# A change to a kernel

A Trainium2 kernel in raw Bass. Each change is traced through the code before it is run; then its result is given, and at the end why.

## The inputs

From the reference program:

~~~python
kernel_name = 'mk_decoder_postln_d2_seqx_r8_5cd9e2'
~~~

The reference program's inputs, by name, type and shape:

~~~text
x: float32 [32, 64, 128]
ctx_1024: float32 [32, 64, 128]
L0_attn_ln1_g: float32 [128]
L0_attn_ln1_b: float32 [128]
L0_attn_ln2_g: float32 [128]
L0_attn_ln2_b: float32 [128]
L0_attn_W1: float32 [128, 512]
L0_attn_b1: float32 [512]
L0_attn_W2: float32 [512, 128]
L0_attn_b2: float32 [128]
L0_xattn_Wq: float32 [128, 128]
L0_xattn_bq: float32 [128]
L0_xattn_Wk: float32 [128, 128]
L0_xattn_bk: float32 [128]
L0_xattn_Wv: float32 [128, 128]
L0_xattn_bv: float32 [128]
L0_xattn_Wo: float32 [128, 128]
L0_xattn_bo: float32 [128]
L0_ffn_wg: float32 [128, 8]
L0_ffn_w1: float32 [8, 128, 512]
L0_ffn_b1: float32 [8, 512]
L0_ffn_w2: float32 [8, 512, 128]
L0_ffn_b2: float32 [8, 128]
L1_attn_W_write: float32 [128, 128]
L1_attn_W_read: float32 [128, 128]
L1_attn_decay: float32 []
L1_attn_log_alpha: float32 []
L1_xattn_w: float32 [128]
L1_xattn_u: float32 [128]
L1_ffn_attention_mask: float32 [4, 1, 512, 512]
L1_ffn_position_ids: int32 [4, 512]
L1_ffn_router_w: float32 [128, 1]
L1_ffn_router_b: float32 [1]
L1_ffn_wq: float32 [128, 128]
L1_ffn_wk: float32 [128, 128]
L1_ffn_wv: float32 [128, 128]
L1_ffn_wo: float32 [128, 128]
L1_ffn_w1: float32 [128, 512]
L1_ffn_w2: float32 [512, 128]
L1_ffn_ln1: float32 [128]
L1_ffn_ln2: float32 [128]
~~~

## The kernel

This version passes the check below. Parts that the changes do not touch are left out, as marked.

~~~python
from contextlib import ExitStack
import numpy as np
import concourse.bass as bass
from concourse import mybir
F32 = mybir.dt.float32
BF16 = mybir.dt.bfloat16
I32 = mybir.dt.int32
ALU = mybir.AluOpType
ACT = mybir.ActivationFunctionType
AX = mybir.AxisListType.X
B, S, D = 32, 64, 128
T = B * S
P = 128
NT = T // P
NQ = NT // 4
H, HD = 16, 8
F = 512
FC = F // P
E, TOPK = 8, 2
CAP = TOPK * ((T + E - 1) // E)
CT = CAP // P
LN_EPS = 1e-5
RMS_EPS = 1e-6
NEG = -1e30
KEEP = int(0.125 * S)
NSEL = KEEP - 1
BPS = P // KEEP
NS = B // BPS
BT = NT // NS
VW = 2 * (HD + 1)
def constants():
# ... lines 32 to 52 left out
    c["row_index"] = np.tile(p[None, :], (P, 1))
    c["decay_steps"] = np.maximum(p[None, :] - 1 - p[:, None], 0)
    c["causal"] = same & (p[None, :] > p[:, None]) & (pos[:, None] > 0)
    c["steps"] = np.tile(np.maximum(k - 1.0, 0.0)[None], (P, 8))
    c["carry"] = np.tile((k > 0)[None], (P, 8))
# ... lines 58 to 67 left out
    at, cols = {}, []
# ... lines 69 to 73 left out
        at[name] = (n, a.shape[1])
# ... lines 75 to 78 left out
def build(nc, io):
    with ExitStack() as ctx:
# ... lines 81 to 84 left out
        x_tok = sb("x_tok", [NT, D])
        x_side = sb("x_side", [NT, D])
        work = sb("work", [NT, D])
        xT0 = sb("xT0", [T + 1])
        xT = xT0[:, 1:T + 1]
        ctxT = sb("ctxT", [T])
        q_diag = sb("q_diag", [NT, 2, P])
        k_comp = sb("k_comp", [NT, 2, S])
        v_pair = sb("v_pair", [B, H // 2, VW])
        k_heads = sb("k_heads", [2, 2, 8, S])
        probs = sb("probs", [2, H * S])
        probsT = sb("probsT", [2, H * S])
# ... lines 97 to 102 left out
        stats = sb("stats", [NT, 6])
        mv = sb("mv", [NT, 2])
# ... lines 105 to 111 left out
        rows = sb("rows", [8, D])
# ... lines 113 to 120 left out
        mw1 = sb("mw1", [E, F])
        mw2 = sb("mw2", [E, FC, D])
# ... lines 123 to 127 left out
        wcomb = sb("wcomb", [4 * P])
        decay = sb("decay", [P])
        seq_mask = sb("seq_mask", [3, P])
        pos_i = sb("pos_i", [NT], I32)
        w_pos = sb("w_pos", [2, NT])
        fqkv = sb("fqkv", [3 * D])
        wqkv = sb("wqkv", [3 * D])
        fwo = sb("fwo", [D])
        fw1 = sb("fw1", [F])
        fw2 = sb("fw2", [FC, D])
        slot_x0 = sb("slot_x0", [NS, D])
        slot_x = sb("slot_x", [NS, D])
        slot_wp = sb("slot_wp", [2 * NS])
        slot_mask = sb("slot_mask", [NS, S])
# ... lines 142 to 158 left out
        def fetched(k, t):
            return x_side[:, t] if k == 0 else k_comp[:, t].rearrange("p g s -> p (g s)")
        with_b2 = routing[:, :].rearrange("p (t d) -> p t d", d=D)
        def route(name, n):
            return routing[:, ROUTE[name]:ROUTE[name] + n]
        def sel(t):
            return mw1[:, t // 4, (t % 4) * P:(t % 4 + 1) * P]
        def selT(t):
            return mw1[:, 4 + t // 4, (t % 4) * P:(t % 4 + 1) * P]
        def rope_z(g, which, half):
# ... lines 169 to 175 stand in the diff
            return hT[:, q % 2, i]
        def con_at(name):
            a, n = CONST_AT[name]
            return con[:, a:a + n]
        ident = con_at("ident")
        COL = {"bq": 0, "bk": 2, "b1": 4, "u": 8, "w": 9, "ln1": 10, "ln2": 11, "router": 12, "decay": 13,
               "log_alpha": 14, "router_b": 15, "half_alpha": 16, "log_gamma": 17, "ed": 18, "eg": 19, "t": 20, "t2": 21, "t3": 22, "bq_scaled": 23}
        def col(name, n=1):
            return cols[:, COL[name]:COL[name] + n]
        bank = ctx.enter_context(nc.psum_tensor("bank", [P, 8, 512], F32))
# ... lines 186 to 199 left out
        def names(stage, *what):
            return {n: sem(f"{stage}_{n}") for n in what}
        class Chain:
            def __init__(self, eng, s):
                self.eng, self.s, self.n = eng, s, 0
            def mark(self, ins):
                self.n += 1
                ins.then_inc(self.s, 1)
                return self.n
            def wait(self, n):
                self.eng.wait_ge(self.s, n)
            def __call__(self, ins):
                self.wait(self.mark(ins))
        def end_stage(eng, n):
            eng.drain().then_inc(stage_end, 1)
            eng.wait_ge(stage_end, 4 * n)
        ATT = ("spread", "scores", "shifted", "exp", "transposed", "evacuated", "weighted", "taken", "seeded", "max", "pad")
        att = {s: names(s, *(ATT if s == "cross" else ATT[:-2])) for s in ("self", "cross", "slots")}
# ... lines 218 to 225 stand in the diff
        s_kv, s_q, s_v_free, s_k_free, s_q_free = (sem(n) for n in ("s_kv", "s_q", "s_v_free", "s_k_free", "s_q_free"))
        s_oT, s_oTs, s_wo = sem("s_oT"), sem("s_oTs"), sem("s_wo")
        s_r = names("route", "logits", "chosen", "ranks", "gap", "exp", "slots", "hot", "found")
        s_moe = names("experts", "zeroed", "stored", "turned", "xT", "out")
# ... lines 230 to 237 stand in the diff
        def head_view(ap):
            return ap.rearrange("p (h k) -> p h k", k=S)
        def o_view(i):
            return bank[:, 6 + i % 2, 0:H * (HD + 1)].rearrange("p (h e) -> p h e", e=HD + 1)
        def att_spread(pool, s, n, before=None, after=None):
            hm = con_at("head_of_row")[:, None, :, None].to_broadcast([P, 2, 8, S])
            for i in range(n):
                if before:
                    before(i)
                if i >= 2:
                    pool.wait_ge(s["scores"], i - 1)
# ... lines 249 to 252 left out
        def att_pe(pe, s, n, mask_lhs, mask_of, seed, have_q=None, have_v=None):
            def scores(i):
# ... lines 255 to 266 left out
                last.then_inc(s["scores"], 1)
            def turn(i):
                pe.wait_ge(s["exp"], i + 1)
# ... lines 270 to 275 left out
            def weigh(i):
                if have_v:
                    have_v(i)
                pe.wait_ge(s["evacuated"], i + 1)
                if i >= 2:
                    pe.wait_ge(s["taken"], i - 1)
                for b in (0, 1):
                    for hp in range(H // 2):
                        at = hp * P + b * S
                        last = nc.tensor.matmul(bank[b * S:(b + 1) * S, 6 + i % 2, hp * VW:(hp + 1) * VW],
                                                probsT[:, i % 2, at:at + S], v_pair[:, 2 * i + b, hp],
                                                start=True, stop=True)
                last.then_inc(s["weighted"], 1)
# ... lines 289 to 318 left out
        def att_dve(dve, s, n, pad, link, also=None):
            def step(i, j):
# ... lines 321 to 354 left out
                if j is not None:
                    link.wait(have_r)
                    nc.vector.tensor_tensor(work[:, j].rearrange("p (h d) -> p h d", d=HD), o_view(j)[:, :, 0:HD],
                                            r[:, :, None].to_broadcast([P, H, HD]), ALU.mult).then_inc(s["taken"], 1)
            for i in range(n + 3):
                step(i if i < n else None, i - 3 if i >= 3 else None)
        def ln_stats(s, t):
            def f(link):
                link(nc.vector.bn_stats(stats[:, t], work[:, t]))
                nc.vector.bn_aggr(mv[:, t], stats[:, t]).then_inc(s["stats"], 1)
            return f
        def ln_apply(dve, s, t, out):
            dve.wait_ge(s["rstd"], s["quads"] + t // 4 + 1)
            return nc.vector.tensor_scalar(out, work[:, t], mv[:, t, 0:1], rstd[:, t:t + 1], ALU.subtract, ALU.mult)
        def ln_dve(dve, s, link, head, tail, lag=8):
            summed, told = {}, {}
            for t in range(NT + lag):
                if t < NT:
                    summed[t] = link.mark(head(t))
                if 1 <= t <= NT:
                    link.wait(summed[t - 1])
                    told[t - 1] = link.mark(nc.vector.bn_stats(stats[:, t - 1], work[:, t - 1]))
                if 2 <= t <= NT + 1:
                    link.wait(told[t - 2])
                    nc.vector.bn_aggr(mv[:, t - 2], stats[:, t - 2]).then_inc(s["stats"], 1)
                if t >= lag:
                    tail(t - lag)
        def rstd_of(pool, s, q, link, eps=LN_EPS):
            t = 4 * q
            pool.wait_ge(s["stats"], s["tiles"] + t + 4)
            link(nc.gpsimd.tensor_scalar(var_e[:, t:t + 4], mv[:, t:t + 4, 1], eps, None, ALU.add))
            nc.gpsimd.tensor_tensor(rstd[:, t:t + 4], var_e[:, t:t + 4], neg_half[:, t:t + 4], ALU.pow).then_inc(s["rstd"], 1)
        def ln_pool(pool, s, link, eps=LN_EPS):
# ... lines 388 to 396 stand in the diff
                last = nc.tensor.transpose(bank[:, bk, j * P:(j + 1) * P], src[:, t], ident)
# ... lines 398 to 404 stand in the diff
                 (mw2[:, :, :, :], "mw2"), (mb1[:, :, :], "mb1"), (mb2[:, :, :], "mb2"),
                 (wcomb[:, 0:2 * P], "w_read_write"), (seq_mask[:, :, :], "seq_mask"), (pos_i[:, :], "pos"),
                 (fqkv[:, :], "fqkv"), (fwo[:, :], "L1_ffn_wo"), (fw1[:, :], "L1_ffn_w1"), (fw2[:, :, :], "fw2"))
        N_W = len(LOADS) + 1
        AHEAD = 4
        CON_FIRST = sum(CONST_AT["head_of_row"])
        @block.sync
        def _(sp):
            sp.dma_start(con[:, 0:CON_FIRST], io["const"][:, 0:CON_FIRST]).then_inc(s_con, 16)
            for q in range(NQ):
                sp.dma_start(k_comp[:, 4 * q:4 * q + 4], io["k_self"][:, 4 * q:4 * q + 4]).then_inc(s_k_in[q], 16)
                sp.dma_start(v_rows[:, 512 * q:512 * (q + 1)], io["v_self"][:, 512 * q:512 * (q + 1)]).then_inc(s_v_in[q], 16)
            sp.dma_start(x_tok[:, :, :], io["x"]).then_inc(s_x, 16)
# ... lines 418 to 421 left out
            sp.dma_start(choice_rows[0:TOPK * T, :].rearrange("(n p) d -> p n d", p=P),
                         hT[:, 0, 0, None, 0:D].to_broadcast([P, TOPK * NT, D])).then_inc(s_moe["zeroed"], 16)
            sp.wait_ge(s_w, 16 * N_W)
            sp.wait_ge(s_x, 16)
            for q in range(NQ):
                sp.wait_ge(ln["ln4"]["y"], ln["ln4"]["tiles"] + 4 * q + 4)
                sp.dma_start(token_rows[q * 512:(q + 1) * 512, :].rearrange("(n p) d -> p n d", p=P),
                             x_tok[:, 4 * q:4 * q + 4]).then_inc(s_moe["stored"], 16)
# ... lines 430 to 432 left out
            for q in range(NQ):
                for k, dst in ((0, x_side[:, 4 * q:4 * q + 4]), (1, k_comp[:, 4 * q:4 * q + 4].rearrange("p t g s -> p t (g s)"))):
                    at = k * T + q * 512
                    sp.dma_start(dst, choice_rows[at:at + 512, :].rearrange("(n p) d -> p n d", p=P)).then_inc(s_fetch[q], 16)
            for q in range(NQ):
                sp.wait_ge(ln["ln8"]["y"], ln["ln8"]["tiles"] + 4 * q + 4)
# ... lines 439 to 442 left out
        def _(pool):
            link = Chain(pool, s_pool)
            tt, ts = nc.gpsimd.tensor_tensor, nc.gpsimd.tensor_scalar
# ... lines 446 to 476 left out
            for q in range(NQ):
                pool.wait_ge(ln["ln3"]["y"], ln["ln3"]["tiles"] + 4 * q + 4)
# ... lines 479 to 492 left out
            pool.wait_ge(s_r["slots"], 1)
            for e in range(AHEAD):
                fetch(e)
            for e in range(E):
                pool.wait_ge(s_moe["out"], e + 1)
                for j in range(CT):
                    at = e * CT + j
                    nc.gpsimd.indirect_dma_start(
                        out=choice_rows[:, :], out_offset=bass.IndirectOffsetOnAxis(ap=place[:, 1, at:at + 1], axis=0),
# ... lines 502 to 518 stand in the diff
                tt(slot_s[:, 4:6], slot_s[:, 2:4], neg_half[:, 0:2], ALU.pow).then_inc(s_slot["rms"], 1)
            rms(1)
            pool.wait_ge(s_slot["keys"], 1)
            att_spread(pool, att["slots"], NS)
            rms(2)
            ln_pool(pool, ln["ln8"], link)
            end_stage(pool, 1)
        @block.tensor
        def _(pe):
            mm, tr = nc.tensor.matmul, nc.tensor.transpose
            def cols4(bk, j, n=P):
                return bank[:, bk, j * n:(j + 1) * n]
# ... lines 531 to 535 left out
            pe.wait_ge(att["self"]["taken"], NT)
            pe.wait_ge(s_w, 16 * N_W)
            for q in range(NQ + 1):
                if q < NQ:
                    ln_pe(pe, ln["ln1"], q, x_side)
                    pe.wait_ge(ln["ln1"]["yT_out"], q + 1)
# ... lines 542 to 563 left out
            def keys_values(q):
# ... lines 565 to 568 left out
                for j in range(8):
                    at = (8 * q + j) * S
# ... lines 571 to 606 left out
                        pe.wait_ge(ln["ln4"]["stats"], ln["ln4"]["tiles"] + 4 * (u - 1))
# ... lines 608 to 627 left out
            last.then_inc(s_r["found"], 1)
            tr(bank[:, 3, 0:P], wcomb[:, P:2 * P], ident).then_inc(s_lin["w"], 1)
            pe.wait_ge(s_lin["w_sb"], 1)
            mm(bank[:, 2, 0:P], wcomb[:, 0:P], wcomb[:, 2 * P:3 * P], start=True, stop=True).then_inc(s_lin["w"], 1)
            pe.wait_ge(s_lin["w_sb"], 2)
            def turn_in(e):
                pe.wait_ge(s_moe_in[e], 16 * CT)
                if e >= 2:
                    pe.wait_ge(s_moe["xT"], e - 1)
# ... lines 637 to 640 left out
            for e in range(E + 1):
                if e < E:
                    pe.wait_ge(s_moe["xT"], e + 1)
                    for f in range(FC):
                        if e >= 1:
                            pe.wait_ge(s_mhT, FC * (e - 1) + f + 1)
                        mm(bank[:, f], mw1[:, e, f * P:(f + 1) * P], probs[:, e % 2, 0:512], start=True, stop=True)                            .then_inc(s_mh, 1)
                if e == 0:
                    turn_in(1)
                if e >= 1:
# ... lines 651 to 653 left out
                        pe.wait_ge(s_moe["out"], v - 1)
                    for j in range(4):
                        for f in range(FC):
                            last = mm(cols4(4 + v % 2, j), hT[:, v % 2, f, j * P:(j + 1) * P], mw2[:, v, f],
                                      start=f == 0, stop=f == FC - 1)
# ... lines 659 to 741 stand in the diff
                    last = tr(cols4(bk, j), sel(4 * q + j), ident)
                last.then_inc(s_sel["turned"], 1)
            pe.wait_ge(s_slot["hn"], 1)
            pe.wait_ge(s_sel["selT"], NQ)
            for g in range(NS):
# ... lines 747 to 765 left out
            pe.wait_ge(att["slots"]["taken"], NS)
# ... lines 767 to 783 left out
            for g in range(NS):
                for f in range(FC):
                    at = 1024 + f * 256 + g * P
# ... lines 787 to 796 left out
        def _(act):
            link = Chain(act, s_act)
            A, cp = nc.scalar.activation, nc.scalar.copy
# ... lines 800 to 833 left out
            for q in range(NQ):
                if q < NQ:
                    act.wait_ge(s_oT, q + 1)
                    if q >= 2:
                        act.wait_ge(s_wo, 4 * (q - 1))
                    cp(probsT[:, q % 2, 0:512], bank[:, q % 2]).then_inc(s_oTs, 1)
            for q in range(NQ):
                ln_act(act, ln["ln4"], q)
            act.wait_ge(s_r["gap"], 1)
# ... lines 843 to 848 stand in the diff
            A(decay[:, :], con_at("decay_steps"), ACT.Exp, scale=col("log_gamma")).then_inc(s_lin["consts"], 1)
            act.wait_ge(s_lin["w"], 1)
            cp(wcomb[:, 2 * P:3 * P], bank[:, 3, 0:P]).then_inc(s_lin["w_sb"], 1)
            act.wait_ge(s_lin["w"], 2)
            cp(wcomb[:, 3 * P:4 * P], bank[:, 2, 0:P]).then_inc(s_lin["w_sb"], 1)
            def input_out(e):
# ... lines 855 to 857 left out
                cp(probs[:, e % 2, 0:512], bank[:, 6 + e % 2]).then_inc(s_moe["xT"], 1)
            input_out(0)
            for e in range(E):
                if e >= 2:
                    act.wait_ge(s_mo, e - 1)
                for f in range(FC):
                    act.wait_ge(s_mh, FC * e + f + 1)
# ... lines 865 to 906 stand in the diff
            cp(hT_flat[:, 256:512], bank[:, 0, 0:256]).then_inc(s_slot["act"], 1)
            act.wait_ge(s_slot["pe"], 2)
            cp(hT_flat[:, 512:768].rearrange("p (g n) -> p g n", g=NS), bank[:, 1:3, 2 * D:3 * D]).then_inc(s_slot["act"], 1)
            act.wait_ge(s_slot["pe"], 3)
            cp(q_diag[:, 0:NS].rearrange("p t g n -> p (t g n)"), bank[:, 3])
            cp(k_comp[:, 0:NS].rearrange("p t g n -> p (t g n)"), bank[:, 4, 0:256]).then_inc(s_slot["keys"], 1)
            att_act(act, att["slots"], NS, False, None)
            act.wait_ge(s_slot["pe"], 4)
            cp(hT_flat[:, 0:256], bank[:, 7, 0:256]).then_inc(s_slot["act"], 1)
            act.wait_ge(s_slot["pe"], 6)
            cp(hT_flat[:, 256:512], bank[:, 0, 0:256]).then_inc(s_slot["act"], 1)
            act.wait_ge(s_slot["pe"], 7)
            A(hT_flat[:, 1024:2048], bank[:, 1:3, :].rearrange("p a n -> p (a n)"), ACT.Gelu_apprx_tanh).then_inc(s_slot["act"], 1)
            end_stage(act, 1)
        @block.vector
        def _(dve):
            link = Chain(dve, s_dve)
            tt, ts, stt, cp = nc.vector.tensor_tensor, nc.vector.tensor_scalar, nc.vector.scalar_tensor_tensor, nc.vector.tensor_copy
            dve.wait_ge(s_con, 16)
            cp(ident_bf[:, :], ident).then_inc(s_setup, 1)
            a = CONST_AT["band"][0]
            cp(mask_bf[:, :, :].rearrange("p a n -> p (a n)"), con[:, a:a + 2 * S]).then_inc(s_setup, 1)
# ... lines 929 to 942 left out
            s1, summed, told, centred = ln["ln1"], {}, {}, {}
# ... lines 944 to 976 left out
            def told_quad(s, q, summed):
                tiles = range(4 * q, 4 * q + 4)
# ... lines 979 to 985 left out
            def sum_quad(q):
                tiles = range(4 * q, 4 * q + 4)
# ... lines 988 to 993 left out
            def second_norm(q, centred):
                tiles = range(4 * q, 4 * q + 4)
# ... lines 996 to 1024 left out
            def head(t):
                dve.wait_ge(s_wo, 4 * (t // 4) + 4)
                dve.wait_ge(s_side, NQ + t // 4 + 1)
                return tt(work[:, t], bank[:, 2 + (t // 4) % 2, (t % 4) * P:(t % 4 + 1) * P], x_side[:, t], ALU.add)
            def tail(t):
                ln_apply(dve, ln["ln4"], t, x_tok[:, t]).then_inc(ln["ln4"]["y"], 1)
# ... lines 1031 to 1058 left out
            tot, run, at = route("tot", 256), route("run", 256), route("at", 256)
# ... lines 1060 to 1068 left out
            rank, valid = route("eq", n), route("logits", n)
# ... lines 1070 to 1079 left out
            told = inside[:, 3:5].rearrange("p a (n j c) -> p (a n) j c", j=CT, c=2)
            link(ts(told[:, :, :, 0], by_tile(1), con_at("row"), None, ALU.mult))
            link(tt(told[:, :, :, 1], by_tile(1), con_at("tile_from_1")[:, :, None].to_broadcast([P, n, CT]), ALU.mult))
            link.wait(have_row)
            for c in range(n // 8):
# ... lines 1085 to 1089 left out
                last.then_inc(s_r["hot"], 1)
# ... lines 1091 to 1094 left out
            dve.wait_ge(s_r["found"], 1)
# ... lines 1096 to 1098 left out
            link(stt(own, a, 0.0, con_at("spare"), ALU.is_lt, ALU.mult))
            link(tt(late, late, a, ALU.add))
            link(ts(place[:, 0], late, 0.0, None, ALU.max))
            tt(place[:, 1], own, a, ALU.add).then_inc(s_r["slots"], 1)
            dve.wait_ge(s_lin["consts"], 1)
            link(ts(col("half_alpha"), col("t3"), 0.5, None, ALU.mult))
# ... lines 1105 to 1201 stand in the diff
                    last = stt(scrap(g + 4 * (src is slot_x)), src[:, g], 1.0, src[:, g], ALU.mult, ALU.mult,
                               accum_out=slot_s[:, g:g + 1])
                last.then_inc(s_slot["squares"], 1)
            def scaled(src, n):
                dve.wait_ge(s_slot["rms"], n)
# ... lines 1207 to 1215 stand in the diff
            for g in range(NS):
                link(ts(ang[:, g], con_at("inv_freq"), slot_wp[:, 2 * g + 1:2 * g + 2], None, ALU.mult))
            link(ts(k, ang, float(1 / (2 * np.pi)), 12582912.0, ALU.mult, ALU.add))
            link(ts(k, k, -12582912.0, None, ALU.add))
            link(stt(ang, k, -6.28125, ang, ALU.mult, ALU.add))
# ... lines 1221 to 1223 left out
            ts(k, k, -1.0, float(np.pi / 2), ALU.mult, ALU.add).then_inc(s_slot["angle"], 1)
# ... lines 1225 to 1260 left out
            def head(t):
                dve.wait_ge(s_sel["back"], t // 4 + 1)
                return stt(work[:, t], x_tok[:, t], ge[:, t:t + 1], bank[:, 4 + t // 4, (t % 4) * P:(t % 4 + 1) * P], ALU.mult, ALU.add)
            def tail(t):
                ln_apply(dve, s, t, x_tok[:, t]).then_inc(s["y"], 1)
            ln_dve(dve, s, link, head, tail)
            end_stage(dve, 1)
def lay_out(i):
# ... lines 1269 to 1276 left out
    a["rows"] = np.tile(np.stack([f(n) for n in ("L0_attn_ln1_g", "L0_attn_ln1_b", "L0_attn_ln2_g", "L0_attn_ln2_b",
# ... lines 1278 to 1316 left out
~~~

## The check

Each version is built for the chip and then run in the instruction-level simulator with its race detector on. The run must end, and the outputs must be finite and agree with the reference within bounds. A version can fail by a data race, a semaphore race, a deadlock, NaN or inf, wrong values, a read of memory that it has not written, or a refusal by the build. The simulator fills memory that was never written with NaN and refuses most reads of bytes that still belong to an earlier tile.

## Change 1, to the kernel above

~~~diff
--- before.py
+++ after.py
@@ -169,7 +169,12 @@
             at = 3072 + g * 512 + which * 256 + half * P
             return hT_flat[:, at:at + P]
         def scrap(i):
-            return probsT[:, :, :].rearrange("p a n -> p (a n)")[:, i * P:(i + 1) * P]
+            return mw2[:, i // 4, i % 4]
+        k_flat = k_heads[:, :, :, :, :].rearrange("p a g h k -> p (a g h k)")
+        def masked(q):
+            return k_flat[:, (q % 2) * 512:(q % 2 + 1) * 512]
+        def values_sb(q):
+            return k_flat[:, 1024 + (q % 2) * 512:1024 + (q % 2 + 1) * 512]
         def seqs(ap):
             return ap.rearrange("p (b s) -> p b s", s=S)
         def rec_b(q, i):
@@ -218,8 +223,11 @@
         LNS = ("stats", "rstd", "y", "yT", "yT_out")
         norm_sems = names("norm", *LNS)
         ln = {s: {**norm_sems, "tiles": NT * i, "quads": NQ * i}
-              for i, s in enumerate(("ln1", "ln3", "ln4", "ln5", "ln6", "ln7", "ln8"))}
+              for i, s in enumerate(("ln1", "ln3", "ln4", "ln5", "ln8"))}
         ln["ln2"] = {**names("norm2", "stats", "rstd"), "tiles": 0, "quads": 0}
+        for s in ("ln6", "ln7"):
+            ln[s] = {**names(s, *LNS), "tiles": 0, "quads": 0}
+        ln["ln5"]["banks"], ln["ln6"]["banks"], ln["ln7"]["banks"] = (3,), (4,), (5,)
         s_h, s_hT, s_o = (sem(n) for n in ("ffn_h", "ffn_hT", "ffn_out"))
         s_mh, s_mhT, s_mo = (sem(n) for n in ("moe_h", "moe_hT", "moe_out"))
         s_side = sem("s_side")
@@ -230,8 +238,8 @@
         s_moe_in = [sem(f"moe_in{e}") for e in range(E)]
         s_moe_st = [sem(f"moe_placed{i}") for i in (0, 1)]
         s_fetch = [sem(f"moe_fetched{i}") for i in range(4)]
-        s_lin = names("lin", "w", "w_sb", "consts", "one_plus", "scores", "masked", "v", "v_sb", "read", "taken")
-        s_rec = names("rec", "ready", "rates", "exp", "ekv", "sum", "tok", "taken")
+        s_lin = names("lin", "w", "w_sb", "consts", "one_plus", "scores", "masked", "v", "v_sb", "read", "taken", "gated", "added")
+        s_rec = names("rec", "ready", "rates", "exp", "ekv", "sum", "tok", "taken", "scan")
         s_sel = names("sel", "weights", "wcol", "rows", "ranked", "sel", "half", "half_sb", "gathered", "turned", "selT", "back")
         s_slot = names("slot", "squares", "rms", "hn", "pe", "act", "angle", "trig", "rope", "keys", "values")
         block = ctx.enter_context(nc.Block())
@@ -388,9 +396,10 @@
             for q in range(NQ):
                 rstd_of(pool, s, q, link, eps)
         def ln_pe(pe, s, quad, src):
-            bk = 6 + quad % 2
-            if s["quads"] + quad >= 2:
-                pe.wait_ge(s["yT_out"], s["quads"] + quad - 1)
+            banks = s.get("banks", (6, 7))
+            bk = banks[quad % len(banks)]
+            if s["quads"] + quad >= len(banks):
+                pe.wait_ge(s["yT_out"], s["quads"] + quad + 1 - len(banks))
             for j in range(4):
                 t = 4 * quad + j
                 pe.wait_ge(s["y"], s["tiles"] + t + 1)
@@ -398,7 +407,8 @@
             last.then_inc(s["yT"], 1)
         def ln_act(act, s, quad):
             act.wait_ge(s["yT"], s["quads"] + quad + 1)
-            nc.scalar.copy(xT[:, quad * 512:(quad + 1) * 512], bank[:, 6 + quad % 2, :]).then_inc(s["yT_out"], 1)
+            banks = s.get("banks", (6, 7))
+            nc.scalar.copy(xT[:, quad * 512:(quad + 1) * 512], bank[:, banks[quad % len(banks)], :]).then_inc(s["yT_out"], 1)
         LOADS = ((rows[:, :, :], "rows"), (cols[:, 0:16], "cols"), (aw1[:, :], "L0_attn_W1"),
                  (aw2[:, :, :], "L0_attn_W2"), (wq[:, :], "wq"), (wk[:, :], "wk"), (wv[:, :], "wv"),
                  (wo[:, :], "wo"), (wg[:, :], "L0_ffn_wg"), (ctxT[:, :], "ctxT"), (mw1[:, :, :], "mw1"),
@@ -502,17 +512,27 @@
                         in_=expert_y(e)[:, j], in_offset=None).then_inc(s_moe_st[e % 2], 16)
                 if e + AHEAD < E:
                     fetch(e + AHEAD)
-            ln_pool(pool, ln["ln5"], link)
-            ln_pool(pool, ln["ln6"], link, LN_EPS / 4)
-            for q in range(NQ):
-                if q >= 2:
-                    pool.wait_ge(s_rec["sum"], q - 1)
-                pool.wait_ge(s_rec["exp"], q + 1)
-                tt(seqs(rec_b(q, 1))[:, :, 2:S], seqs(rec_b(q, 0))[:, :, 1:S - 1],
-                   seqs(ctxT[:, q * 512:(q + 1) * 512])[:, :, 1:S - 1], ALU.mult).then_inc(s_rec["ekv"], 1)
-                if q >= 1:
-                    rstd_of(pool, ln["ln7"], q - 1, link)
-            rstd_of(pool, ln["ln7"], NQ - 1, link)
+            def add_first(q):
+                pool.wait_ge(s_lin["gated"], q + 1)
+                side = x_side[:, 4 * q:4 * q + 4]
+                tt(side, side, x_tok[:, 4 * q:4 * q + 4], ALU.add).then_inc(s_lin["added"], 1)
+            add_first(0)
+            for w in range(NQ + 2):
+                if w < NQ:
+                    rstd_of(pool, ln["ln5"], w, link)
+                if w + 1 < NQ:
+                    add_first(w + 1)
+                q = w - 1
+                if 0 <= q < NQ:
+                    rstd_of(pool, ln["ln6"], q, link, LN_EPS / 4)
+                if w >= 2:
+                    rstd_of(pool, ln["ln7"], w - 2, link)
+                if 0 <= q < NQ:
+                    if q >= 2:
+                        pool.wait_ge(s_rec["sum"], q - 1)
+                    pool.wait_ge(s_rec["exp"], q + 1)
+                    tt(seqs(rec_b(q, 1))[:, :, 2:S], seqs(rec_b(q, 0))[:, :, 1:S - 1],
+                       seqs(ctxT[:, q * 512:(q + 1) * 512])[:, :, 1:S - 1], ALU.mult).then_inc(s_rec["ekv"], 1)
             def rms(n):
                 pool.wait_ge(s_slot["squares"], n)
                 link(ts(slot_s[:, 2:4], slot_s[:, 0:2], 1.0 / D, RMS_EPS, ALU.mult, ALU.add))
@@ -659,83 +679,83 @@
                         if j == 2 and e + 1 < E:
                             turn_in(e + 1)
                     last.then_inc(s_mo, 1)
-            for q in range(NQ):
-                ln_pe(pe, ln["ln5"], q, x_tok)
-            for q in range(NQ + 2):
+            for w in range(NQ + 3):
+                q = w - 3
+                if q >= 0:
+                    pe.wait_ge(ln["ln7"]["yT_out"], q + 1)
+                    if q >= 1:
+                        pe.wait_ge(s_sel["wcol"], q)
+                    for t in range(4 * q, 4 * q + 4):
+                        last = mm(bank[:, 6, t:t + 1], xT[:, t * P:(t + 1) * P], col("router"), start=True, stop=True)
+                    last.then_inc(s_sel["weights"], 1)
+                    pe.wait_ge(s_sel["wcol"], q + 1)
+                    if q >= 1:
+                        pe.wait_ge(s_sel["ranked"], 4 * q)
+                    for j in range(4):
+                        last = tr(cols4(7, j), w_pos[:, 0, 4 * q + j:4 * q + j + 1].to_broadcast([P, P]), ident)
+                    last.then_inc(s_sel["rows"], 1)
+                q = w - 2
+                if 0 <= q < NQ:
+                    pe.wait_ge(s_rec["sum"], q + 1)
+                    if w <= NQ:
+                        pe.wait_ge(s_lin["masked"], w)
+                    for j in range(4):
+                        last = tr(cols4(0, j), probsT[:, q % 2, j * P:(j + 1) * P], ident)
+                    last.then_inc(s_rec["tok"], 1)
+                q = w
                 if q < NQ:
+                    ln_pe(pe, ln["ln5"], q, x_tok)
                     if q >= 2:
-                        pe.wait_ge(s_lin["masked"], q - 1)
-                        pe.wait_ge(s_lin["v_sb"], q - 1)
+                        pe.wait_ge(s_rec["taken"], q - 1)
+                    if q >= 1:
+                        pe.wait_ge(s_lin["masked"], q)
+                        pe.wait_ge(s_lin["v_sb"], q)
                     pe.wait_ge(ln["ln5"]["yT_out"], ln["ln5"]["quads"] + q + 1)
                     for j in range(4):
                         at = (4 * q + j) * P
-                        last = mm(cols4(q % 2, j), xT0[:, at:at + P], xT[:, at:at + P], start=True, stop=True)
+                        last = mm(cols4(0, j), xT0[:, at:at + P], xT[:, at:at + P], start=True, stop=True)
                     last.then_inc(s_lin["scores"], 1)
                     for j in range(4):
                         at = (4 * q + j) * P
-                        last = mm(cols4(2 + q % 2, j), xT[:, at:at + P], wcomb[:, 3 * P:4 * P], start=True, stop=True)
+                        last = mm(cols4(1, j), xT[:, at:at + P], wcomb[:, 3 * P:4 * P], start=True, stop=True)
                     last.then_inc(s_lin["v"], 1)
-                if 1 <= q <= NQ:
-                    u = q - 1
-                    pe.wait_ge(s_lin["masked"], u + 1)
-                    pe.wait_ge(s_lin["v_sb"], u + 1)
-                    if u >= 2:
-                        pe.wait_ge(s_lin["taken"], 4 * (u - 1))
+                    pe.wait_ge(s_lin["masked"], q + 1)
+                    pe.wait_ge(s_lin["v_sb"], q + 1)
+                    if q >= 1:
+                        pe.wait_ge(s_lin["taken"], q)
                     for j in range(4):
-                        mm(cols4(4 + u % 2, j), probs[:, u % 2, j * P:(j + 1) * P], probsT[:, u % 2, j * P:(j + 1) * P],
-                           start=True, stop=True).then_inc(s_lin["read"], 1)
-                if q >= 2:
-                    ln_pe(pe, ln["ln6"], q - 2, x_tok)
+                        last = mm(cols4(2, j), masked(q)[:, j * P:(j + 1) * P], values_sb(q)[:, j * P:(j + 1) * P],
+                                  start=True, stop=True)
+                    last.then_inc(s_lin["read"], 1)
+                if 1 <= w <= NQ:
+                    ln_pe(pe, ln["ln6"], w - 1, x_tok)
+                if 2 <= w <= NQ + 1:
+                    ln_pe(pe, ln["ln7"], w - 2, x_tok)
             for q in range(NQ + 1):
                 if q < NQ:
-                    pe.wait_ge(s_rec["sum"], q + 1)
-                    if q >= 2:
-                        pe.wait_ge(s_rec["taken"], q - 1)
-                    for j in range(4):
-                        last = tr(cols4(q % 2, j), probsT[:, q % 2, j * P:(j + 1) * P], ident)
-                    last.then_inc(s_rec["tok"], 1)
-                if q >= 1:
-                    ln_pe(pe, ln["ln7"], q - 1, x_tok)
-            pe.wait_ge(s_rec["taken"], NQ)
-            for t in range(NT):
-                if t % 4 == 0:
-                    pe.wait_ge(ln["ln7"]["yT_out"], ln["ln7"]["quads"] + t // 4 + 1)
-                last = mm(bank[:, 0, t:t + 1], xT[:, t * P:(t + 1) * P], col("router"), start=True, stop=True)
-            last.then_inc(s_sel["weights"], 1)
-            pe.wait_ge(s_sel["wcol"], 1)
-            for q in range(NQ):
-                if q >= 2:
-                    pe.wait_ge(s_sel["ranked"], 4 * (q - 1))
-                for j in range(4):
-                    t = 4 * q + j
-                    last = tr(cols4(1 + q % 2, j), w_pos[:, 0, t:t + 1].to_broadcast([P, P]), ident)
-                last.then_inc(s_sel["rows"], 1)
-            for t in range(NT):
-                g, i = t // BT, t % BT
-                pe.wait_ge(s_sel["sel"], t + 1)
-                mm(bank[:, 3, g * P:(g + 1) * P], sel(t), x_tok[:, t], start=i == 0, stop=i == BT - 1)
-            for t in range(NT):
-                g, i = t // BT, t % BT
-                mm(bank[:, 4, 2 * g:2 * g + 2], sel(t), w_pos[:, :, t], start=i == 0, stop=i == BT - 1)
-            for q in range(NQ + 1):
-                if q < NQ:
+                    for t in range(4 * q, 4 * q + 4):
+                        g, i = t // BT, t % BT
+                        pe.wait_ge(s_sel["sel"], t + 1)
+                        mm(bank[:, 3, g * P:(g + 1) * P], sel(t), x_tok[:, t], start=i == 0, stop=i == BT - 1)
+                    for t in range(4 * q, 4 * q + 4):
+                        g, i = t // BT, t % BT
+                        mm(bank[:, 4, 2 * g:2 * g + 2], sel(t), w_pos[:, :, t], start=i == 0, stop=i == BT - 1)
                     if q >= 2:
                         pe.wait_ge(s_sel["half_sb"], q - 1)
                     for j in range(4):
                         t = 4 * q + j
-                        last = mm(cols4(5 + q % 2, j), seq_mask[:, min(t, 2)], sel(t), start=True, stop=True)
+                        last = mm(cols4(1 + q % 2, j), seq_mask[:, min(t, 2)], sel(t), start=True, stop=True)
                     last.then_inc(s_sel["half"], 1)
                 if q >= 1:
                     pe.wait_ge(s_sel["half_sb"], q)
                     for j in range(4):
                         t = 4 * (q - 1) + j
                         g, i = t // BT, t % BT
-                        last = mm(bank[:, 7, g * P:(g + 1) * P], probs[:, (q - 1) % 2, j * P:(j + 1) * P], sel(t),
+                        last = mm(bank[:, 0, g * P:(g + 1) * P], probs[:, (q - 1) % 2, j * P:(j + 1) * P], sel(t),
                                   start=i == 0, stop=i == BT - 1)
             last.then_inc(s_sel["gathered"], 1)
-            pe.wait_ge(s_sel["ranked"], NT)
-            for q in range(NQ):
-                bk = (0, 1, 2, 0)[q]
+            for q in range(NQ):
+                bk = (5, 6, 7, 5)[q]
                 if q == 3:
                     pe.wait_ge(s_sel["selT"], 1)
                 for j in range(4):
@@ -843,6 +863,8 @@
             A(route("e", NT), route("e", NT), ACT.Exp).then_inc(s_r["exp"], 1)
             link(A(col("t"), col("decay"), ACT.Exp, scale=-1.0))
             A(col("t3"), col("log_alpha"), ACT.Exp).then_inc(s_lin["consts"], 1)
+            A(col("ed"), col("w"), ACT.Exp, scale=-1.0)
+            A(col("eg"), col("w"), ACT.Exp).then_inc(s_rec["rates"], 1)
             act.wait_ge(s_lin["one_plus"], 1)
             link(A(col("log_gamma"), col("t2"), ACT.Ln))
             link(nc.scalar.mul(col("log_gamma"), col("log_gamma"), -1.0))
@@ -865,42 +887,49 @@
                     A(hT[:, e % 2, f], bank[:, f], ACT.Relu, bias=mb1[:, e, f:f + 1]).then_inc(s_mhT, 1)
                 if e + 1 < E:
                     input_out(e + 1)
-            for q in range(NQ):
-                ln_act(act, ln["ln5"], q)
-            for q in range(NQ + 2):
+            def gate(q):
+                act.wait_ge(s_fetch[q], 32)
+                for t in range(4 * q, 4 * q + 4):
+                    A(fetched(0, t), fetched(0, t), ACT.Copy, scale=route("m0", NT)[:, t:t + 1])
+                    last = A(fetched(1, t), fetched(1, t), ACT.Copy, scale=route("m1", NT)[:, t:t + 1])
+                last.then_inc(s_lin["gated"], 1)
+            act.wait_ge(s_r["slots"], 1)
+            gate(0)
+            for w in range(NQ + 2):
+                if w + 1 < NQ:
+                    gate(w + 1)
+                q = w - 2
+                if q >= 0:
+                    act.wait_ge(s_rec["tok"], q + 1)
+                    cp(work[:, 4 * q:4 * q + 4].rearrange("p t d -> p (t d)"), bank[:, 0]).then_inc(s_rec["taken"], 1)
+                q = w
                 if q < NQ:
+                    ln_act(act, ln["ln5"], q)
                     act.wait_ge(s_lin["v"], q + 1)
                     if q >= 2:
-                        act.wait_ge(s_lin["read"], 4 * (q - 1))
-                    cp(probsT[:, q % 2, 0:512], bank[:, 2 + q % 2]).then_inc(s_lin["v_sb"], 1)
-                if q >= 2:
-                    ln_act(act, ln["ln6"], q - 2)
-            act.wait_ge(s_rec["ready"], 1)
-            A(col("ed"), col("w"), ACT.Exp, scale=-1.0)
-            A(col("eg"), col("w"), ACT.Exp).then_inc(s_rec["rates"], 1)
-            for q in range(NQ + 1):
-                if q < NQ:
+                        act.wait_ge(s_lin["read"], q - 1)
+                    cp(values_sb(q), bank[:, 1]).then_inc(s_lin["v_sb"], 1)
+                q = w - 1
+                if 0 <= q < NQ:
+                    ln_act(act, ln["ln6"], q)
                     k = xT[:, q * 512:(q + 1) * 512]
-                    act.wait_ge(ln["ln6"]["yT_out"], ln["ln6"]["quads"] + q + 1)
+                    act.wait_ge(ln["ln6"]["yT_out"], q + 1)
+                    act.wait_ge(s_rec["ready"], 1)
                     if q >= 2:
                         act.wait_ge(s_rec["sum"], q - 1)
+                    A(seqs(rec_b(q, 2))[:, :, 2:S], seqs(k)[:, :, 1:S - 1], ACT.Exp, scale=-1.0).then_inc(s_rec["scan"], 1)
                     A(rec_b(q, 0), k, ACT.Exp)
-                    A(seqs(rec_b(q, 2))[:, :, 2:S], seqs(k)[:, :, 1:S - 1], ACT.Exp, scale=-1.0)
                     A(rec_b(q, 3), k, ACT.Exp, bias=col("u")).then_inc(s_rec["exp"], 1)
-                if q >= 1:
-                    u = q - 1
-                    act.wait_ge(s_rec["tok"], u + 1)
-                    cp(work[:, 4 * u:4 * u + 4].rearrange("p t d -> p (t d)"), bank[:, u % 2]).then_inc(s_rec["taken"], 1)
-            for q in range(NQ):
-                ln_act(act, ln["ln7"], q)
+                if w >= 2:
+                    ln_act(act, ln["ln7"], w - 2)
             for q in range(NQ):
                 act.wait_ge(s_sel["half"], q + 1)
                 if q >= 2:
                     act.wait_ge(s_sel["half"], q + 1)
-                cp(probs[:, q % 2, 0:512], bank[:, 5 + q % 2]).then_inc(s_sel["half_sb"], 1)
+                cp(probs[:, q % 2, 0:512], bank[:, 1 + q % 2]).then_inc(s_sel["half_sb"], 1)
             for q in range(NQ):
                 act.wait_ge(s_sel["turned"], q + 1)
-                cp(mw1[:, 4 + q, :], bank[:, (0, 1, 2, 0)[q]]).then_inc(s_sel["selT"], 1)
+                cp(mw1[:, 4 + q, :], bank[:, (5, 6, 7, 5)[q]]).then_inc(s_sel["selT"], 1)
             act.wait_ge(s_slot["angle"], 1)
             A(slot_trig[:, :, :, :], slot_angle[:, :, :, :], ACT.Sin).then_inc(s_slot["trig"], 1)
             act.wait_ge(s_slot["pe"], 1)
@@ -1105,97 +1134,121 @@
             ts(col("t2"), col("t"), 1.0, None, ALU.add).then_inc(s_lin["one_plus"], 1)
             dve.wait_ge(s_lin["consts"], 2)
             link(tt(decay[:, :], decay[:, :], con_at("causal"), ALU.mult))
-            s = ln["ln5"]
+            dve.wait_ge(s_rec["rates"], 1)
+            ed, eg = probsT[:, 0, 512:1024], probsT[:, 1, 512:1024]
+            ts(ed, con_at("carry"), col("ed"), None, ALU.mult)
+            ts(eg, con_at("carry"), col("eg"), None, ALU.mult)
+            ts(wqkv[:, 0:D], fqkv[:, 0:D], col("ln1"), HD ** -0.5, ALU.mult, ALU.mult)
+            ts(wqkv[:, D:3 * D], fqkv[:, D:3 * D], col("ln1"), None, ALU.mult)
+            ts(fw1[:, :], fw1[:, :], col("ln2"), None, ALU.mult)
+            link(cp(w_pos[:, 1], pos_i[:, :]))
             for e in range(E):
                 dve.wait_ge(s_mo, e + 1)
                 if e >= 2:
                     dve.wait_ge(s_moe_st[e % 2], 16 * CT * (e // 2))
                 tt(expert_y(e), bank[:, 4 + e % 2].rearrange("p (t d) -> p t d", d=D),
                    mb2[:, e:e + 1].to_broadcast([P, 4, D]), ALU.add).then_inc(s_moe["out"], 1)
-            def head(t):
-                dve.wait_ge(s_fetch[t // 4], 32)
-                link(stt(work[:, t], fetched(0, t), route("m0", NT)[:, t:t + 1], x_tok[:, t], ALU.mult, ALU.add))
-                return stt(work[:, t], fetched(1, t), route("m1", NT)[:, t:t + 1], work[:, t], ALU.mult, ALU.add)
-            def tail(t):
-                ln_apply(dve, s, t, x_tok[:, t]).then_inc(s["y"], 1)
-            ln_dve(dve, s, link, head, tail)
-            s = ln["ln6"]
-            for q in range(NQ + 2):
-                if q < NQ:
-                    dve.wait_ge(s_lin["scores"], q + 1)
-                    if q >= 2:
-                        dve.wait_ge(s_lin["read"], 4 * (q - 1))
-                    tt(probs[:, q % 2, 0:512].rearrange("p (t n) -> p t n", n=P), bank[:, q % 2].rearrange("p (t n) -> p t n", n=P),
-                       decay[:, None, :].to_broadcast([P, 4, P]), ALU.mult).then_inc(s_lin["masked"], 1)
-                if 1 <= q <= NQ:
-                    for t in range(4 * q - 4, 4 * q):
-                        dve.wait_ge(s_lin["read"], 4 * q)
-                        stt(work[:, t], bank[:, 4 + (q - 1) % 2, (t % 4) * P:(t % 4 + 1) * P], col("half_alpha"), x_tok[:, t],
-                            ALU.mult, ALU.add).then_inc(s_lin["taken"], 1)
-                        dve.wait_ge(s_lin["taken"], t + 1)
-                        ln_stats(s, t)(link)
-                if q >= 2:
-                    for t in range(4 * q - 8, 4 * q - 4):
-                        ln_apply(dve, s, t, x_tok[:, t]).then_inc(s["y"], 1)
-            s = ln["ln7"]
             for j in (0, 1):
                 for i in (1, 2):
                     last = nc.vector.memset(seqs(rec_b(j, i))[:, :, 0:2], 0.0)
             last.then_inc(s_rec["ready"], 1)
-            dve.wait_ge(s_rec["rates"], 1)
-            ed, eg = probsT[:, 0, 512:1024], probsT[:, 1, 512:1024]
-            link(ts(ed, con_at("carry"), col("ed"), None, ALU.mult))
-            link(ts(eg, con_at("carry"), col("eg"), None, ALU.mult))
-            for q in range(NQ + 2):
-                if q < NQ:
-                    a, bb, m = probs[:, q % 2, 0:512], probs[:, q % 2, 512:1024], probsT[:, q % 2, 0:512]
-                    c = ctxT[:, q * 512:(q + 1) * 512]
-                    dve.wait_ge(s_rec["exp"], q + 1)
-                    link(nc.vector.tensor_tensor_scan(bb, eg, rec_b(q, 2), 0.0, ALU.mult, ALU.add))
-                    dve.wait_ge(s_rec["ekv"], q + 1)
-                    link(nc.vector.tensor_tensor_scan(a, ed, rec_b(q, 1), 0.0, ALU.mult, ALU.add))
-                    link(tt(bb, bb, c, ALU.mult))
-                    link(tt(bb, bb, con_at("steps"), ALU.add))
-                    link(tt(bb, bb, rec_b(q, 3), ALU.mult))
-                    link(tt(bb, bb, a, ALU.add))
-                    if q >= 2:
-                        dve.wait_ge(s_rec["tok"], q - 1)
-                    tt(m, bb, xT[:, q * 512:(q + 1) * 512], ALU.add).then_inc(s_rec["sum"], 1)
-                if 1 <= q <= NQ:
-                    dve.wait_ge(s_rec["taken"], q)
-                    for t in range(4 * q - 4, 4 * q):
-                        ln_stats(s, t)(link)
+            def quad(ap, q):
+                return ap[:, 4 * q:4 * q + 4]
+            def told(s, q, n=None):
+                if n:
+                    link.wait(n)
+                marks = [link.mark(nc.vector.bn_stats(stats[:, t], work[:, t])) for t in range(4 * q, 4 * q + 4)]
+                for t in range(4 * q, 4 * q + 4):
+                    link.wait(marks[t % 4])
+                    nc.vector.bn_aggr(mv[:, t], stats[:, t]).then_inc(s["stats"], 1)
+            def norm(s, q):
+                for t in range(4 * q, 4 * q + 4):
+                    ln_apply(dve, s, t, x_tok[:, t]).then_inc(s["y"], 1)
+            def experts_sum(q):
+                dve.wait_ge(s_lin["added"], q + 1)
+                dve.wait_ge(s_lin["gated"], q + 1)
+                told(ln["ln5"], q, link.mark(tt(quad(work, q), quad(x_side, q), quad(k_comp, q).rearrange("p t g s -> p t (g s)"),
+                                                ALU.add)))
+            def mask_scores(q):
+                dve.wait_ge(s_lin["scores"], q + 1)
                 if q >= 2:
-                    for t in range(4 * q - 8, 4 * q - 4):
-                        ln_apply(dve, s, t, x_tok[:, t]).then_inc(s["y"], 1)
-            cp(w_pos[:, 1], pos_i[:, :])
-            dve.wait_ge(s_sel["weights"], 1)
-            ts(w_pos[:, 0], bank[:, 0, 0:NT], col("router_b"), None, ALU.add).then_inc(s_sel["wcol"], 1)
-            dve.wait_ge(s_sel["wcol"], 1)
+                    dve.wait_ge(s_lin["read"], q - 1)
+                tt(masked(q).rearrange("p (t n) -> p t n", n=P), bank[:, 0].rearrange("p (t n) -> p t n", n=P),
+                   decay[:, None, :].to_broadcast([P, 4, P]), ALU.mult).then_inc(s_lin["masked"], 1)
+            def add_reads(q):
+                dve.wait_ge(s_lin["read"], q + 1)
+                stt(quad(work, q), bank[:, 2].rearrange("p (t n) -> p t n", n=P), col("half_alpha"), quad(x_tok, q),
+                    ALU.mult, ALU.add).then_inc(s_lin["taken"], 1)
+                dve.wait_ge(s_lin["taken"], q + 1)
+                told(ln["ln6"], q)
+            def recurrence(q):
+                a, bb, m = probs[:, q % 2, 0:512], probs[:, q % 2, 512:1024], probsT[:, q % 2, 0:512]
+                c = ctxT[:, q * 512:(q + 1) * 512]
+                dve.wait_ge(s_rec["scan"], q + 1)
+                link(nc.vector.tensor_tensor_scan(bb, eg, rec_b(q, 2), 0.0, ALU.mult, ALU.add))
+                have_b = link.mark(tt(bb, bb, c, ALU.mult))
+                dve.wait_ge(s_rec["ekv"], q + 1)
+                have_a = link.mark(nc.vector.tensor_tensor_scan(a, ed, rec_b(q, 1), 0.0, ALU.mult, ALU.add))
+                link.wait(have_b)
+                link(tt(bb, bb, con_at("steps"), ALU.add))
+                link(tt(bb, bb, rec_b(q, 3), ALU.mult))
+                link.wait(have_a)
+                link(tt(bb, bb, a, ALU.add))
+                if q >= 2:
+                    dve.wait_ge(s_rec["tok"], q - 1)
+                tt(m, bb, xT[:, q * 512:(q + 1) * 512], ALU.add).then_inc(s_rec["sum"], 1)
             gt, tie, ge = route("gt", NT), route("tie", NT), route("ge", NT)
-            for t in range(NT):
-                dve.wait_ge(s_sel["rows"], t // 4 + 1)
-                if t >= 5:
-                    dve.wait_ge(s_sel["ranked"], t - 4)
-                row = bank[:, 1 + (t // 4) % 2, (t % 4) * P:(t % 4 + 1) * P]
-                for n, op, m, o in ((0, ALU.is_gt, "same_seq", gt), (1, ALU.is_equal, "same_seq_before", tie), (2, ALU.is_ge, "same_seq", ge)):
-                    last = stt(scrap((t % 5) * 3 + n), row, w_pos[:, 0, t:t + 1], con_at(m), op, ALU.mult, accum_out=o[:, t:t + 1])
-                last.then_inc(s_sel["ranked"], 1)
-            dve.wait_ge(s_sel["ranked"], NT)
-            link(tt(gt, gt, tie, ALU.add))
-            link(ts(tie, gt, float(NSEL), None, ALU.is_lt))
-            link(tt(gt, gt, con_at("slot_base"), ALU.add))
-            link(tt(gt, gt, tie, ALU.mult))
-            link(ts(gt, gt, -1.0, None, ALU.add))
-            link(ts(ge, ge, float(NSEL), 1.0, ALU.is_gt, ALU.add))
-            for t in range(NT):
-                ts(sel(t), con_at("row_index"), gt[:, t:t + 1], None, ALU.is_equal).then_inc(s_sel["sel"], 1)
+            def weigh(q):
+                dve.wait_ge(s_sel["weights"], q + 1)
+                ts(w_pos[:, 0, 4 * q:4 * q + 4], bank[:, 6, 4 * q:4 * q + 4], col("router_b"), None, ALU.add).then_inc(s_sel["wcol"], 1)
+            def rank(q):
+                dve.wait_ge(s_sel["wcol"], q + 1)
+                dve.wait_ge(s_sel["rows"], q + 1)
+                for t in range(4 * q, 4 * q + 4):
+                    if t >= 10:
+                        dve.wait_ge(s_sel["ranked"], t - 9)
+                    row = bank[:, 7, (t % 4) * P:(t % 4 + 1) * P]
+                    for n, op, m, o in ((0, ALU.is_gt, "same_seq", gt), (1, ALU.is_equal, "same_seq_before", tie), (2, ALU.is_ge, "same_seq", ge)):
+                        last = stt(scrap((t % 10) * 3 + n), row, w_pos[:, 0, t:t + 1], con_at(m), op, ALU.mult, accum_out=o[:, t:t + 1])
+                    last.then_inc(s_sel["ranked"], 1)
+                dve.wait_ge(s_sel["ranked"], 4 * q + 4)
+                r = slice(4 * q, 4 * q + 4)
+                link(tt(gt[:, r], gt[:, r], tie[:, r], ALU.add))
+                link(ts(tie[:, r], gt[:, r], float(NSEL), None, ALU.is_lt))
+                link(tt(gt[:, r], gt[:, r], con_at("slot_base")[:, r], ALU.add))
+                link(tt(gt[:, r], gt[:, r], tie[:, r], ALU.mult))
+                link(ts(ge[:, r], ge[:, r], float(NSEL), 1.0, ALU.is_gt, ALU.add))
+                link(ts(gt[:, r], gt[:, r], -1.0, None, ALU.add))
+                for t in range(4 * q, 4 * q + 4):
+                    ts(sel(t), con_at("row_index"), gt[:, t:t + 1], None, ALU.is_equal).then_inc(s_sel["sel"], 1)
+            for w in range(NQ + 3):
+                if w < NQ:
+                    experts_sum(w)
+                if w >= 3:
+                    weigh(w - 3)
+                if 2 <= w < NQ + 2:
+                    recurrence(w - 2)
+                if w < NQ:
+                    norm(ln["ln5"], w)
+                if w >= 3:
+                    rank(w - 3)
+                if 1 <= w <= NQ:
+                    add_reads(w - 1)
+                if 2 <= w < NQ + 2:
+                    dve.wait_ge(s_rec["taken"], w - 1)
+                    told(ln["ln7"], w - 2)
+                if w < NQ:
+                    mask_scores(w)
+                if 1 <= w <= NQ:
+                    norm(ln["ln6"], w - 1)
+                if 2 <= w < NQ + 2:
+                    norm(ln["ln7"], w - 2)
             dve.wait_ge(s_sel["gathered"], 1)
-            cp(slot_x0[:, :, :].rearrange("p g d -> p (g d)"), bank[:, 3, 0:NS * D])
             cp(slot_wp[:, :], bank[:, 4, 0:2 * NS])
+            link(cp(slot_x0[:, :, :].rearrange("p g d -> p (g d)"), bank[:, 3, 0:NS * D]))
             for b in (0, 1):
                 r = slice(64 * b, 64 * b + 64)
-                tt(slot_mask[r], bank[r, 7, 0:NS * P].rearrange("p (g b k) -> p g b k", b=2, k=S)[:, :, b],
+                tt(slot_mask[r], bank[r, 0, 0:NS * P].rearrange("p (g b k) -> p g b k", b=2, k=S)[:, :, b],
                    con_at("slot_block")[r, None, :].to_broadcast([64, NS, S]), ALU.add)
             def squares_of(src):
                 for g in range(NS):
@@ -1207,9 +1260,6 @@
                 for g in range(NS):
                     last = ts(hT_flat[:, g * P:(g + 1) * P], src[:, g], slot_s[:, 4 + g:5 + g], None, ALU.mult)
                 last.then_inc(s_slot["hn"], 1)
-            ts(wqkv[:, 0:D], fqkv[:, 0:D], col("ln1"), HD ** -0.5, ALU.mult, ALU.mult)
-            ts(wqkv[:, D:3 * D], fqkv[:, D:3 * D], col("ln1"), None, ALU.mult)
-            link(ts(fw1[:, :], fw1[:, :], col("ln2"), None, ALU.mult))
             squares_of(slot_x0)
             link(nc.vector.memset(hT_flat[:, 3072:4096], 0.0))
             ang, k = slot_angle[:, 0], slot_angle[:, 1]
~~~

### Trace

1. The diff, hunk by hunk.
- `scrap` moves from `probsT` to `mw2[:, i // 4, i % 4]`; `masked(q)` and `values_sb(q)` are 512-float pieces of `k_heads`.
- ln6 and ln7 get their own semaphores; ln8 becomes index 4; ln5, ln6, ln7 use banks 3, 4, 5. New semaphores are `gated`, `added`, `scan`.
- `ln_pe` and `ln_act` take `banks`.
- Pool: `add_first`, and `rstd_of` and `ekv` interleaved over w.
- PE: one loop over w = 0..6 covers scores, values, reads, tok, router weights and rows; then gather on banks 3, 4, 0, halves on 1/2, turns on 5, 6, 7, 5.
- ACT: early `rates`, `gate`, and a loop w = 0..5.
- DVE: weight scaling, `ed`, `eg`, `w_pos[:, 1]` move before the experts; then a loop w = 0..6; slot reads follow the new banks.

2. Sizes. NT = 16, NQ = 4, E = 8, NS = 2, BT = 8. `k_heads` holds 2*2*8*64 = 2048 floats; `masked` takes 0..1023 and `values_sb` 1024..2047. `scrap` reaches (9*3+2) = 29, so `mw2[:, 7, 1]`, in range. In the printed text `mw2` is last read by expert 7's matmuls, and DVE waits `s_mo` 8 before any rank. Reuse at t = 10 waits `ranked` 1, which is tile 0. Closed.

3. Norm counts. ln5 has tiles 48 and quads 12. Its first transpose waits `yT_out` 12 + 0 + 1 - 1 = 12, the sum of ln1, ln3 and ln4. ln8 starts at tiles 64, quads 16, exactly after ln5, because ln6 and ln7 left the shared set. With two default banks the wait is `quads + quad - 1`, as before. With one bank, quad 1 of ln6 waits `yT_out` 1. Counts agree.

4. Does the shifted operand `xT0[:, at:at + P]` meet a quad already overwritten by ln6? Scores of quad w read xT column 512w-1, in quad w-1. ACT at w runs `ln_act(ln5, w)`, then `act.wait_ge(s_lin["v"], q + 1)`, and only then `ln_act(ln6, w - 1)`. Scores precede the v matmuls on PE, whose matmuls complete in program order by the Trainium skill's TensorE page. So the column still holds the ln5 value and nothing races.

5. Bank 0 carries scores and tok. At w = 2 PE waits `masked` 2, writes tok(0), then waits `taken` 1 before scores(2). At w = 4, tok(2) waits `masked` 4. At w = 5 the guard `w <= NQ` is false: does tok(3) overwrite tok(2) while ACT reads it? PE waits `sum` 4, and DVE reaches recurrence(3) only after `dve.wait_ge(s_rec["taken"], w - 1)` at w = 4, value 3. The read is finished.

6. Other banks. Bank 1 waits `v_sb` q. Bank 2 waits lin `taken` q, now one per quad, with `read` also one per quad; DVE and ACT reuse their halves of `k_heads` at q >= 2 after `read` q-1. Bank 6: router quad q waits `wcol` q. Bank 7: quad q waits `ranked` 4q. Expert 7's bank 5 was read by DVE under `out` 8; Pool waits for 8 before scattering, but the SP lines linking scatter to fetch are left out. PE's bank 5 use also follows many later DVE increments, so DVE's FIFO covers it.

7. Gating. ACT waits `s_fetch[q]` 32, the full count of the two DMAs, and scales `x_side` and `k_comp` in place, with `m0`/`m1` as [P, 1] scales, which the ScalarE page allows. Pool waits `gated` and adds `x_tok`, SBUF only. DVE waits both `added` and `gated`, and overwrites `x_tok` only after rstd of the resulting stats. The lines that write `m0`/`m1` are left out; ACT waits `s_r["slots"]`, raised late in the DVE routing. Rank(0) writes `gt` at w = 3 after `gated` 4, so even overlap with m0/m1 would be harmless.

8. Recurrence. `ready` follows the four memsets of `hT`, after `s_mo` 8 closes the experts' reads. ACT waits `ready`, and from q = 2 `sum` q-1, before refilling. `scan` is raised by the write of rec_b(q, 2), the only ACT buffer the first scan reads. `ekv` follows `exp`, covering rec_b(q, 3). `have_b` is waited before `steps`, `have_a` before adding a. `m` at q >= 2 waits `tok` q-1. Values equal the old formula.

9. Early `ed`/`eg` in `probsT[:, *, 512:1024]`. Printed users of `probsT` between are none: experts use `probs` and `hT`, and `scrap` has left. The definition of `expert_y` is left out, so its location cannot be checked. `link(cp(w_pos...))` follows them on DVE's FIFO, so the later scan has a completed wait. `rates` is raised before ACT's wait on `one_plus`, while DVE raises `one_plus` before waiting `rates`; no cycle.

10. Deadlock check, w = 0: DVE sums quad 0 (added 1), Pool rstd, DVE norm, PE transpose, ACT copy, PE scores 1 and v 1, ACT v_sb 1, DVE masked 1, PE read 1. w = 1: add_reads(0) takes read 1; Pool does rstd ln5(1), add_first(2) needing `gated` 3, which ACT's `gate(2)` gives first in w = 1; then rstd ln6(0). ACT then raises scan and exp 1, Pool ekv 1.
w = 2: recurrence(0) gives sum 1, PE tok 1, ACT taken 1; DVE told ln7(0) precedes `norm(ln6, 1)`, so Pool's ln6 then ln7 order is met.

11. w = 3: PE starts with ln7 `yT_out` 1, done by ACT at the end of w = 2; DVE weigh(0) precedes the recurrence, rows arrive before rank(0). Pool's `ekv` 3 needs sum 1. w = 4: recurrence(2) has ekv 3 from Pool's w = 3; ACT exp 4 needs sum 2. w = 5: Pool's ekv 4 was issued in w = 4 with sum 2; ACT copies ln7(3). w = 6: weigh(3), rank(3). Every wait has an earlier producer.

12. DVE buffers. `work(q)` is read by norm ln6 at w = q+1, before `sum` q+1 lets ACT overwrite it at q+2. `mv` of a quad is rewritten only after DVE waited its rstd, so Pool has read it. `x_tok(q)` read by `add_reads` follows `read`, for which PE waited the ln5 `y`.

13. Rank by quad. Each stt column is complete under `ranked` 4q+4; the gt chain links each step, and moving the ge line between changes nothing. `w_pos[:, 0]` is waited with `wcol`.

14. Gather. Bank 3 accumulates g = 0 over t = 0..7, then g = 1; `start` at t = 8 clears bits of a finished group only. Banks 4 and 0 likewise. Half banks 1/2 wait `half_sb` q-1. Bank 5 for turns is free after ln7 `yT_out` 4, bank 6 after `wcol` 4, bank 7 after `sel` 16; the fourth turn waits `selT` 1. DVE reads 3, 4, 0 before `hn`, which PE waits. `link(cp(slot_x0...))` supplies the wait that the moved fw1 link gave.

15. No deciding fault is found. The riskiest new accesses are tok(3) in bank 0, closed by DVE's wait on `s_rec["taken"]` 3, and the shifted xT read, closed by ACT's wait on `s_lin["v"]`. The remaining doubt is the unseen place of `expert_y`. The forecast is that the version passes.

Verdict before the run: it passes the check (chance of passing: 84 in 100).

### Result

The version passed the check.

## Why change 1 passed

A near version failed with a data race:

~~~text
RaceCondition: Single-core race (core 0)
READ(slot_x0) without proper synchronization with prior op WRITE(slot_x0) which is DVE instruction #850, but this READ is only synchronized with DVE instructions through #849.
Prior Instruction I-5088 : DVE TensorCopy wait:S[sel_gathered]>=1 out=[dt.float32@slot_x0_set:[[256, 128], [1, 256]]] in=[dt.float32@bank_set+1536:[[4096, 128], [1, 256]]] 
[cut]
~~~

From that version to this one:

~~~diff
--- before.py
+++ after.py
@@ -1245,6 +1245,6 @@
                     norm(ln["ln7"], w - 2)
             dve.wait_ge(s_sel["gathered"], 1)
-            cp(slot_x0[:, :, :].rearrange("p g d -> p (g d)"), bank[:, 3, 0:NS * D])
             cp(slot_wp[:, :], bank[:, 4, 0:2 * NS])
+            link(cp(slot_x0[:, :, :].rearrange("p g d -> p (g d)"), bank[:, 3, 0:NS * D]))
             for b in (0, 1):
                 r = slice(64 * b, 64 * b + 64)
~~~

The change moves `link(ts(fw1[:, :], fw1[:, :], col("ln2"), None, ALU.mult))` ahead of the expert loop. It used to stand between the copy into `slot_x0` and `squares_of(slot_x0)`. Its wait on the DVE chain semaphore also covered that earlier DVE copy. Without it, the two `slot_mask` instructions that follow supply no wait.

In this version `link(cp(slot_x0[:, :, :]...))` marks the copy itself and waits for it. `squares_of` therefore reads finished data. `cp(slot_wp...)` stands before that wait on the same queue and is covered too.

The near version has a plain `cp` into `slot_x0`. Its message names that write as DVE #850 and says that the read is synchronized only through #849. The reader's instruction is not printed; it is likely the first `stt` of `squares_of(slot_x0)`.

The deciding rule comes from the message: a DVE read of a DVE write needs a completed wait or an explicit drain, and queue order alone is not enough. The Trainium skill's VectorE page also says that DRAIN does not make a same-engine read-after-write safe. In its measured cases, however, one intervening DVE op removed the stale read, and three stood between here. Whether the near version would go wrong on a chip is not run.

The trace in hindsight. The forecast was right. Step 14 decided it: it says that `link(cp(slot_x0...))` "supplies the wait that the moved fw1 link gave", which the near run confirms. Step 15 ranked tok(3) and the shifted `xT` read as riskier and did not return to this spot. Steps 6, 7 and 9 touched left-out lines: the link from scatter to fetch, the writers of `m0` and `m1`, and the place of `expert_y`. The pass settles these doubts for the simulator's check, and nothing about the chip.

To carry over. When a linked DVE instruction is moved away, list the unlinked DVE writes before its old place and check that each later DVE read of them still has a completed wait or an explicit drain in between.
